# Vision transformer with two attention stages and a top-two expert layer

A Trainium2 kernel in raw Bass, and a series of changes to it. Each change is traced through the code, then its result is given.

The kernel embeds 64 images, padded to 66, as 22 tiles of three images (111 token rows each), applies two attention stages with layer norms, and adds a top-two mixture of eight experts to the residual held in `h`. Sync issues the loads and stores, the Tensor engine does matmuls and transposes into eight PSUM banks, Vector evacuates, normalises and gates, Scalar does `Exp`, `Gelu` and copies, and GPSIMD turns the statistics into `mean` and `rstd`. The attention stages are software pipelines over tiles with two-slot buffers such as `xn`, `qx`, `kt` and `vt`. The expert loop makes 8 times 11 blocks of two tiles, through `s_ps`, `ht` and `bank[0]` and `bank[1]`, with expert weights in two slots. Every order between engines, and the order between a DMA and its reader, comes from explicit semaphore counts.

## The inputs

The reference program's inputs, by name, type and shape:

~~~text
x: float32 [64, 3, 96, 96]
L0_tok_W: float32 [192, 768]
L0_tok_b: float32 [192]
L0_tok_class_token: float32 [1, 192]
L0_tok_pos_embedding: float32 [37, 192]
L0_attn_Wq: float32 [192, 192]
L0_attn_bq: float32 [192]
L0_attn_Wk: float32 [192, 192]
L0_attn_bk: float32 [192]
L0_attn_Wv: float32 [192, 192]
L0_attn_bv: float32 [192]
L0_ffn_ln1_g: float32 [192]
L0_ffn_ln1_b: float32 [192]
L0_ffn_qkv_w: float32 [192, 576]
L0_ffn_qkv_b: float32 [576]
L0_ffn_proj_w: float32 [192, 192]
L0_ffn_proj_b: float32 [192]
L0_ffn_ln2_g: float32 [192]
L0_ffn_ln2_b: float32 [192]
L0_ffn_gate_w: float32 [192, 8]
L0_ffn_w1: float32 [8, 192, 768]
L0_ffn_b1: float32 [8, 768]
L0_ffn_w2: float32 [8, 768, 192]
L0_ffn_b2: float32 [8, 192]
~~~

## The kernel

This version passes the check below.

~~~python
import numpy as np
import concourse.bass as bass
from concourse import mybir
from contextlib import ExitStack
IMAGES, CHANNELS, SIDE, PATCH = 64, 3, 96, 16
PER_SIDE = SIDE // PATCH
PATCHES = PER_SIDE * PER_SIDE
TOK = PATCHES + 1
DIM, HEADS = 192, 12
HD = DIM // HEADS
EXPERTS, HID = 8, 768
PIX = CHANNELS * PATCH * PATCH
P = 128
TI = 3
TT = TI * TOK
NT = -(-IMAGES // TI)
TAIL = (IMAGES - (NT - 1) * TI) * TOK
GT = 2
NG = NT // GT
KC = PIX // P
D1 = DIM - P
AUG = D1 + 4
SLOT = 32
SH = P // SLOT
MT = HEADS // SH
VW = HD + 1
BIG = float(2 ** 40)
EPS = 1e-5
RSTD_OPS = 8
HC = HID // P
BT = 2
BLK = BT * TT
NB = NT // BT
def inside(t, off):
    return not isinstance(t, int) or 0 <= t + off < NT
def build(nc, x, pos, tok_b, cls, w_emb, wqk_a, wqk_b, wv_a, wv_b, ln1, ln2, proj, gate, w1, b1, w2, b2,
          ident_in, aug_in, iota_in, out):
    f32 = mybir.dt.float32
    u32 = mybir.dt.uint32
    ALU, ACT, AX = mybir.AluOpType, mybir.ActivationFunctionType, mybir.AxisListType.X
    ctx = ExitStack()
    with ctx:
        def sb(name, shape, dt=f32):
            return ctx.enter_context(nc.sbuf_tensor(name, shape, dt))
        def sem(name):
            return ctx.enter_context(nc.semaphore(name))
        ident = sb("ident", [P, P])
        posb = sb("posb", [TT, DIM])
        bias_cls = sb("bias_cls", [TT, DIM])
        wemb = sb("wemb", [P, KC, DIM])
        wqka = sb("wqka", [P, 2, 2 * MT * P])
        wqkb = sb("wqkb", [AUG, 2, 2 * MT * P])
        wva = sb("wva", [P, 2, HEADS * VW])
        wvb = sb("wvb", [AUG, 2, HEADS * VW])
        lnw = sb("lnw", [P, 2, 4])
        projw = sb("projw", [P, 2, DIM])
        gatew = sb("gatew", [P, 2, EXPERTS])
        b2s = sb("b2s", [AUG, 2, DIM])
        iota = sb("iota", [TT, NT, EXPERTS])
        patches = sb("patches", [P, 2, GT, KC, TT])
        h = sb("h", [TT, NT, DIM])
        xall = sb("xall", [TT, NT, DIM])
        oall = sb("oall", [TT, NT, DIM])
        stats = sb("stats", [TT, 4, NT, 2, 3])
        mean = sb("mean", [TT, 4, NT])
        rstd = sb("rstd", [TT, 4, NT])
        gap = sb("gap", [TT, NT])
        half = sb("half", [TT, NT])
        xn = sb("xn", [TT, 2, DIM])
        xt_a = sb("xt_a", [P, 2, TT])
        xt_b = sb("xt_b", [AUG, 2, TT])
        qx = sb("qx", [P, 2, MT, SH, TT])
        kt = sb("kt", [P, 2, MT, TT])
        vt = sb("vt", [TT, 2, HEADS, VW])
        mx = sb("mx", [TT, MT, P])
        pt = sb("pt", [TT, HEADS, TT])
        rs = sb("rs", [TT, HEADS])
        onorm = sb("onorm", [TT, DIM])
        xnt_a = sb("xnt_a", [P, NT * TT])
        xnt_b = sb("xnt_b", [AUG, NT * TT])
        logits = sb("logits", [TT, NT, EXPERTS])
        first = sb("first", [TT, NT, EXPERTS])
        second = sb("second", [TT, NT, EXPERTS])
        gm = sb("gm", [TT, 4, NT])
        gates = sb("gates", [TT, NT, EXPERTS])
        w1s = sb("w1s", [P, 2, 2, HID])
        w2s = sb("w2s", [P, 2, HC, DIM])
        ht = sb("ht", [P, 1, HC, BLK])
        res = h
        bank = [ctx.enter_context(nc.psum_tensor(f"bank{i}", [P, 512], f32)) for i in range(5)]
        s_ps = ctx.enter_context(nc.psum_tensor("s_ps", [P, 3, 512], f32))
        allbanks = [b[:, :] for b in bank] + [s_ps[:, i, :] for i in range(3)]
        v_ps, q_ps, k_ps, o_ps, m_ps = bank
        consts = sem("consts")
        wemb_in, wqkv_in, late_in = sem("wemb_in"), sem("wqkv_in"), sem("late_in")
        x_in = [sem("x_in0"), sem("x_in1")]
        zeroed, posb_a, posb_ready = sem("zeroed"), sem("posb_a"), sem("posb_ready")
        half_set = sem("half_set")
        em_done, ea_done = sem("em_done"), sem("ea_done")
        block = ctx.enter_context(nc.Block())
        L = [dict((n, sem(f"{n}_{l}")) for n in (
            "stat", "rstd", "xn", "t_done", "xt", "q_done", "k_done", "v_done", "q_ready", "k_ready",
            "v_ready", "s_done", "max", "mt_done", "m_ready", "st_done", "exp", "av", "rec", "nrm", "norm"))
            for l in range(2)]
        x0, xstat, xrstd = sem("x0"), sem("xstat"), sem("xrstd")
        ot_done, ot_ready, pj_done, x2, x2stat, x2rstd, resd = (
            sem(n) for n in ("ot_done", "ot_ready", "pj_done", "x2", "x2stat", "x2rstd", "resd"))
        nn, nt_done, nt_ready, g_done, logits_in, gchain, gdiff, gexp = (
            sem(n) for n in ("nn", "nt_done", "nt_ready", "g_done", "logits_in", "gchain", "gdiff", "gexp"))
        w_in = [sem("w_in0"), sem("w_in1")]
        h_done, gelu, y_done, y_added, stored = (sem(n) for n in ("h_done", "gelu", "y_done", "y_added", "stored"))
        CONSTS = 16 * (1 + 2 * TI + 4)
        @block.sync
        def _(sp):
            def load_group(g, p):
                sp.dma_start(patches[:, p].rearrange("p g c t -> p (g c t)"),
                             x[bass.ds(g, 1), :, :].rearrange("a p n -> (a p) n")).then_inc(x_in[p], 16)
            load_group(0, 0)
            sp.dma_start(ident[:, :], ident_in).then_inc(consts, 16)
            sp.dma_start(wemb[:, :, :], w_emb.rearrange("(c p) d -> p c d", p=P)).then_inc(wemb_in, 16)
            load_group(1, 1)
            for i in range(TI):
                sp.dma_start(posb[i * TOK:(i + 1) * TOK, :], pos).then_inc(consts, 16)
            sp.dma_start(bias_cls[:, :], tok_b).then_inc(posb_a, 16)
            sp.wait_ge(posb_a, 16)
            for i in range(TI):
                sp.dma_start(bias_cls[i * TOK:i * TOK + 1, :], cls).then_inc(consts, 16)
            for i in range(2):
                sp.dma_start(xt_b[D1:AUG, i, :], aug_in[:, 0:TT]).then_inc(consts, 16)
            sp.dma_start(xnt_b[D1:AUG, :], aug_in).then_inc(consts, 16)
            sp.dma_start(iota[:, :, :], iota_in).then_inc(consts, 16)
            sp.dma_start(wqka[:, :, :], wqk_a.rearrange("l p n -> p l n")).then_inc(wqkv_in, 16)
            sp.dma_start(wqkb[:, :, :], wqk_b.rearrange("l p n -> p l n")).then_inc(wqkv_in, 16)
            sp.dma_start(wva[:, :, :], wv_a.rearrange("l p n -> p l n")).then_inc(wqkv_in, 16)
            sp.dma_start(wvb[:, :, :], wv_b.rearrange("l p n -> p l n")).then_inc(wqkv_in, 16)
            sp.dma_start(lnw[:, 0, :], ln1).then_inc(late_in, 16)
            sp.dma_start(lnw[:, 1, :], ln2).then_inc(late_in, 16)
            sp.dma_start(projw[:, 0, :], proj[0:P, :]).then_inc(late_in, 16)
            sp.dma_start(projw[0:D1 + 1, 1, :], proj[P:, :]).then_inc(late_in, 16)
            sp.dma_start(gatew[:, 0, :], gate[0:P, :]).then_inc(late_in, 16)
            sp.dma_start(gatew[0:D1, 1, :], gate[P:, :]).then_inc(late_in, 16)
            with sp.Fori(2, NG - 1, 2) as g:
                for p in range(2):
                    sp.wait_ge(em_done, (g + p - 1) * GT)
                    load_group(g + p, p)
            sp.wait_ge(em_done, (NG - 2) * GT)
            load_group(NG - 1, 0)
            def load_expert(e, p):
                sp.dma_start(w1s[:, p, 0, :], w1[e, 0:P, :]).then_inc(w_in[p], 16)
                sp.dma_start(w1s[0:D1, p, 1, :], w1[e, P:, :]).then_inc(w_in[p], 16)
                sp.dma_start(w1s[D1:D1 + 1, p, 1, :], b1[bass.ds(e, 1), :]).then_inc(w_in[p], 16)
                sp.dma_start(b2s[D1:D1 + 1, p, :], b2[bass.ds(e, 1), :]).then_inc(w_in[p], 16)
                sp.dma_start(w2s[:, p, :, :], w2[e].rearrange("(c p) d -> p c d", p=P)).then_inc(w_in[p], 16)
            for e in range(2):
                load_expert(e, e)
            with sp.Fori(2, EXPERTS - 1, 2) as e:
                for p in range(2):
                    sp.wait_ge(y_done, (e + (p - 1)) * NB)
                    load_expert(e + p, p)
            with sp.Fori(0, NT - 1) as t:
                sp.wait_ge(y_added, (EXPERTS - 1) * NT + t + 1)
                sp.dma_start(out[bass.ds(t, 1), :, :].rearrange("a t d -> (a t) d"),
                             res[:, bass.ds(t, 1), :].rearrange("p a d -> p (a d)")).then_inc(stored, 16)
            sp.wait_ge(y_added, EXPERTS * NT)
            sp.dma_start(out[NT - 1, 0:TAIL, :], res[0:TAIL, NT - 1, :]).then_inc(stored, 16)
            sp.wait_ge(stored, 16 * NT)
        @block.tensor
        def _(pe):
            def embed(g, p):
                pe.wait_ge(x_in[p], 8 * (g - p) + 16)
                for j in range(GT):
                    if not isinstance(g, int) or g >= 1:
                        pe.wait_ge(ea_done, g * GT + j - 1)
                    for c in range(KC):
                        last = nc.tensor.matmul(allbanks[6 + j % 2][0:TT, 0:DIM],
                                                patches[:, p, j, c, :], wemb[:, c, :],
                                                start=(c == 0), stop=(c == KC - 1))
                    last.then_inc(em_done, 1)
            pe.wait_ge(consts, CONSTS)
            pe.wait_ge(wemb_in, 16)
            embed(0, 0)
            with pe.Fori(1, NG - 1, 2) as g:
                embed(g, 1)
                embed(g + 1, 0)
            pe.wait_ge(wqkv_in, 64)
            for l in range(2):
                s = L[l]
                def tr(t, p):
                    pe.wait_ge(s["xn"], t + 1)
                    if not isinstance(t, int) or t >= 1:
                        pe.wait_ge(s["xt"], t)
                    nc.tensor.transpose(o_ps[:, 256:256 + TT], xn[:, p, 0:P], ident[0:TT, 0:TT])
                    nc.tensor.transpose(o_ps[0:D1, 384:384 + TT], xn[:, p, P:DIM],
                                        ident[0:TT, 0:TT]).then_inc(s["t_done"], 1)
                def qkv(t, p):
                    pe.wait_ge(s["xt"], t + 1)
                    for o, ps, name in ((0, q_ps, "q_done"), (MT, k_ps, "k_done")):
                        for m in range(MT):
                            c0 = (o + m) * P
                            nc.tensor.matmul(ps[:, m * TT:(m + 1) * TT], wqka[:, l, c0:c0 + P], xt_a[:, p, :],
                                             start=True, stop=False)
                            last = nc.tensor.matmul(ps[:, m * TT:(m + 1) * TT], wqkb[:, l, c0:c0 + P],
                                                    xt_b[:, p, :], start=False, stop=True)
                        last.then_inc(s[name], 1)
                    if not isinstance(t, int) or t >= 1:
                        pe.wait_ge(s["v_ready"], t)
                    nc.tensor.matmul(v_ps[0:TT, 0:HEADS * VW], xt_a[:, p, :], wva[:, l, :], start=True, stop=False)
                    nc.tensor.matmul(v_ps[0:TT, 0:HEADS * VW], xt_b[:, p, :], wvb[:, l, :], start=False,
                                     stop=True).then_inc(s["v_done"], 1)
                def scores(t, p):
                    pe.wait_ge(s["q_ready"], t + 1)
                    pe.wait_ge(s["k_ready"], t + 1)
                    for m in range(MT):
                        if not isinstance(t, int) or t >= 1:
                            pe.wait_ge(s["exp"], 3 * t - 2 + m)
                        for i in range(SH):
                            last = nc.tensor.matmul(s_ps[0:TT, m, i * TT:(i + 1) * TT], qx[:, p, m, i, :],
                                                    kt[:, p, m, :], start=True, stop=True)
                        last.then_inc(s["s_done"], 1)
                def max_t(t):
                    pe.wait_ge(s["max"], t + 1)
                    for m in range(MT):
                        last = nc.tensor.transpose(m_ps[:, m * TT:(m + 1) * TT], mx[:, m, :], ident[0:TT, 0:TT])
                    last.then_inc(s["mt_done"], 1)
                def scores_t(t, p):
                    pe.wait_ge(s["m_ready"], t + 1)
                    for m in range(MT):
                        nc.tensor.matmul(s_ps[0:TT, m, 0:SH * TT], kt[:, p, m, :],
                                         qx[:, p, m, :, :].rearrange("p i t -> p (i t)"),
                                         start=True, stop=True).then_inc(s["st_done"], 1)
                def attend(t, p):
                    pe.wait_ge(s["exp"], 3 * t + 3)
                    pe.wait_ge(s["v_ready"], t + 1)
                    if not isinstance(t, int) or t >= 1:
                        pe.wait_ge(s["norm"], t)
                    for hd in range(HEADS):
                        last = nc.tensor.matmul(o_ps[0:TT, hd * VW:(hd + 1) * VW], pt[:, hd, :], vt[:, p, hd, :],
                                                start=True, stop=True)
                    last.then_inc(s["av"], 1)
                def step(t, p):
                    scores(t, p)
                    if inside(t, 1):
                        qkv(t + 1, 1 - p)
                    max_t(t)
                    if inside(t, -1):
                        attend(t - 1, 1 - p)
                    if inside(t, 2):
                        tr(t + 2, p)
                    scores_t(t, p)
                tr(0, 0)
                tr(1, 1)
                qkv(0, 0)
                step(0, 0)
                with pe.Fori(1, NT - 4, 2) as t:
                    step(t, 1)
                    step(t + 1, 0)
                for t in range(NT - 3, NT):
                    step(t, t % 2)
                attend(NT - 1, 1)
            pe.wait_ge(late_in, 16 * 6)
            def oproj(t, p):
                pe.wait_ge(ot_ready, t + 1)
                if not isinstance(t, int) or t >= 2:
                    pe.wait_ge(x2, t - 1)
                nc.tensor.matmul(bank[2 + p][0:TT, 0:DIM], xt_a[:, p, :], projw[:, 0, :], start=True, stop=False)
                nc.tensor.matmul(bank[2 + p][0:TT, 0:DIM], xt_b[0:D1 + 1, p, :], projw[0:D1 + 1, 1, :],
                                 start=False, stop=True).then_inc(pj_done, 1)
            def pair(first, second):
                def two(t):
                    first(t + 1, 1)
                    second(t, 0)
                    first(t + 2, 0)
                    second(t + 1, 1)
                first(0, 0)
                two(0)
                with pe.Fori(2, NT - 3, 2) as t:
                    two(t)
                first(NT - 1, 1)
                second(NT - 2, 0)
                second(NT - 1, 1)
            def oproj_t(t, p):
                pe.wait_ge(nn, t + 1)
                if not isinstance(t, int) or t >= 2:
                    pe.wait_ge(ot_ready, t - 1)
                nc.tensor.transpose(bank[p][:, 0:TT], xn[:, p, 0:P], ident[0:TT, 0:TT])
                nc.tensor.transpose(bank[p][0:D1, P:P + TT], xn[:, p, P:DIM], ident[0:TT, 0:TT]).then_inc(ot_done, 1)
            pair(oproj_t, oproj)
            def n_t(t, p):
                pe.wait_ge(nn, NT + t + 1)
                if not isinstance(t, int) or t >= 2:
                    pe.wait_ge(nt_ready, t - 1)
                nc.tensor.transpose(bank[p][:, 0:TT], xn[:, p, 0:P], ident[0:TT, 0:TT])
                nc.tensor.transpose(bank[p][0:D1, P:P + TT], xn[:, p, P:DIM], ident[0:TT, 0:TT]).then_inc(nt_done, 1)
            def n_g(t, p):
                pe.wait_ge(nt_ready, t + 1)
                if not isinstance(t, int) or t >= 2:
                    pe.wait_ge(logits_in, t - 1)
                nc.tensor.matmul(bank[2 + p][0:TT, 0:EXPERTS], xt_a[:, p, :], gatew[:, 0, :], start=True, stop=False)
                nc.tensor.matmul(bank[2 + p][0:TT, 0:EXPERTS], xt_b[0:D1, p, :], gatew[0:D1, 1, :],
                                 start=False, stop=True).then_inc(g_done, 1)
            pair(n_t, n_g)
            def ex_h(col, p, n):
                if not isinstance(n, int) or n >= 1:
                    pe.wait_ge(gelu, n)
                for c in range(HC):
                    o = s_ps[:, c // 2, (c % 2) * BLK:(c % 2 + 1) * BLK]
                    nc.tensor.matmul(o, w1s[:, p, 0, c * P:(c + 1) * P], xnt_a[:, bass.ds(col, BLK)],
                                     start=True, stop=False)
                    last = nc.tensor.matmul(o, w1s[0:D1 + 1, p, 1, c * P:(c + 1) * P],
                                            xnt_b[0:D1 + 1, bass.ds(col, BLK)], start=False, stop=True)
                last.then_inc(h_done, 1)
            def ex_y(p, n):
                pe.wait_ge(gelu, n + 1)
                if not isinstance(n, int) or n >= 1:
                    pe.wait_ge(y_added, BT * n)
                for j in range(BT):
                    for c in range(HC):
                        nc.tensor.matmul(bank[j][0:TT, 0:DIM], ht[:, 0, c, j * TT:(j + 1) * TT],
                                         w2s[:, p, c, :], start=(c == 0), stop=False)
                    last = nc.tensor.matmul(bank[j][0:TT, 0:DIM], xt_b[D1:D1 + 1, 0, :], b2s[D1:D1 + 1, p, :],
                                            start=False, stop=True)
                last.then_inc(y_done, 1)
            with pe.Fori(0, EXPERTS - 1, 2) as e:
                for p in range(2):
                    with pe.Fori(0, NB) as b:
                        n = pe.snap((e + p) * NB + b)
                        col = pe.snap(b * BLK)
                        pe.wait_ge(w_in[p], 40 * e + 80)
                        ex_h(col, p, n)
                        ex_y(p, n)
        @block.vector
        def _(dve):
            V = nc.vector
            def emb_add(t, j):
                dve.wait_ge(em_done, t + 1)
                V.tensor_tensor(h[:, bass.ds(t, 1), :].rearrange("p a d -> p (a d)"),
                                allbanks[6 + j][0:TT, 0:DIM], posb[:, :], ALU.add).then_inc(ea_done, 1)
                tile_stats(h, t, 0, ea_done, L[0]["stat"])
            def tile_stats(src, t, which, written, stat_s):
                dve.wait_ge(written, t + 1)
                dve.wait_ge(zeroed, 2)
                V.bn_stats(stats[:, which, bass.ds(t, 1)].rearrange("p a h c -> p (a h c)"),
                           src[:, bass.ds(t, 1), :].rearrange("p a d -> p (a d)")).then_inc(stat_s, 1)
            def normalise(src, t, p, which, done):
                V.tensor_scalar(xn[:, p, :], src[:, bass.ds(t, 1), :].rearrange("p a d -> p (a d)"),
                                mean[:, which, bass.ds(t, 1)],
                                rstd[:, which, bass.ds(t, 1)], ALU.subtract, ALU.mult).then_inc(done, 1)
            V.memset(qx[:, :, :, :, :], 0.0).then_inc(zeroed, 1)
            V.memset(mx[:, :, :], 0.0).then_inc(zeroed, 1)
            dve.wait_ge(zeroed, 2)
            dve.wait_ge(consts, CONSTS)
            V.tensor_tensor(posb[:, :], posb[:, :], bias_cls[:, :], ALU.add).then_inc(posb_ready, 1)
            dve.wait_ge(posb_ready, 1)
            with dve.Fori(0, NT - 1, 2) as t:
                emb_add(t, 0)
                emb_add(t + 1, 1)
            dve.wait_ge(late_in, 16 * 6)
            for l in range(2):
                s = L[l]
                src, which = (h, 0) if l == 0 else (xall, 2)
                if l == 1:
                    dve.wait_ge(xrstd, RSTD_OPS)
                    with dve.Fori(0, NT) as t:
                        V.tensor_scalar(xall[:, bass.ds(t, 1), :].rearrange("p a d -> p (a d)"),
                                        h[:, bass.ds(t, 1), :].rearrange("p a d -> p (a d)"),
                                        mean[:, 1, bass.ds(t, 1)],
                                        rstd[:, 1, bass.ds(t, 1)], ALU.subtract, ALU.mult).then_inc(x0, 1)
                        tile_stats(xall, t, 2, x0, s["stat"])
                def ln(t, p):
                    normalise(src, t, p, which, s["xn"])
                def xt_ev(t, p):
                    dve.wait_ge(s["t_done"], t + 1)
                    if l == 0:
                        V.tensor_copy(xt_a[:, p, :], o_ps[:, 256:256 + TT])
                        V.tensor_copy(xt_b[0:D1, p, :], o_ps[0:D1, 384:384 + TT]).then_inc(s["xt"], 1)
                    else:
                        V.tensor_scalar(xt_a[:, p, :], o_ps[:, 256:256 + TT], lnw[:, 0, 0:1], lnw[:, 0, 1:2],
                                        ALU.mult, ALU.add)
                        V.tensor_scalar(xt_b[0:D1, p, :], o_ps[0:D1, 384:384 + TT], lnw[0:D1, 0, 2:3],
                                        lnw[0:D1, 0, 3:4], ALU.mult, ALU.add).then_inc(s["xt"], 1)
                def k_ev(t, p):
                    dve.wait_ge(s["k_done"], t + 1)
                    V.tensor_copy(kt[:, p, :, :].rearrange("p m t -> p (m t)"),
                                  k_ps[:, 0:MT * TT]).then_inc(s["k_ready"], 1)
                def v_ev(t, p):
                    dve.wait_ge(s["v_done"], t + 1)
                    if not isinstance(t, int) or t >= 2:
                        dve.wait_ge(s["av"], t - 1)
                    V.tensor_copy(vt[:, p, :, :].rearrange("p h d -> p (h d)"),
                                  v_ps[0:TT, 0:HEADS * VW]).then_inc(s["v_ready"], 1)
                def maxes(t):
                    for m in range(MT):
                        dve.wait_ge(s["s_done"], 3 * t + m + 1)
                        last = V.tensor_reduce(
                            mx[:, m, :].rearrange("p (i c) -> p i c", c=SLOT)[:, :, 0:1],
                            s_ps[0:TT, m, 0:SH * TT].rearrange("p (i t) -> p i t", t=TT), AX, ALU.max, negate=True)
                    last.then_inc(s["max"], 1)
                def take(t):
                    dve.wait_ge(s["av"], t + 1)
                    o = o_ps[0:TT, 0:HEADS * VW].rearrange("p (h d) -> p h d", d=VW)
                    V.reciprocal(rs[:, :], o[:, :, HD:VW].rearrange("p h a -> p (h a)")).then_inc(s["rec"], 1)
                    dve.wait_ge(s["rec"], t + 1)
                    tile = (onorm[:, :] if l == 0 else
                            oall[:, bass.ds(t, 1), :].rearrange("p a d -> p (a d)"))
                    V.tensor_tensor(tile.rearrange("p (h d) -> p h d", d=HD), o[:, :, 0:HD],
                                    rs[:, :].rearrange("p (h a) -> p h a", a=1).to_broadcast([TT, HEADS, HD]),
                                    ALU.mult).then_inc(s["norm"], 1)
                    if l == 0:
                        dve.wait_ge(s["norm"], t + 1)
                        ht_ = h[:, bass.ds(t, 1), :].rearrange("p a d -> p (a d)")
                        V.tensor_tensor(ht_, ht_, onorm[:, :], ALU.add).then_inc(s["nrm"], 1)
                        tile_stats(h, t, 1, s["nrm"], xstat)
                def step(t, p):
                    maxes(t)
                    if inside(t, 1):
                        k_ev(t + 1, 1 - p)
                        v_ev(t + 1, 1 - p)
                    if inside(t, 2):
                        xt_ev(t + 2, p)
                    if inside(t, -1):
                        take(t - 1)
                    if inside(t, 3):
                        ln(t + 3, 1 - p)
                dve.wait_ge(s["rstd"], RSTD_OPS)
                ln(0, 0)
                ln(1, 1)
                xt_ev(0, 0)
                ln(2, 0)
                xt_ev(1, 1)
                k_ev(0, 0)
                v_ev(0, 0)
                step(0, 0)
                with dve.Fori(1, NT - 4, 2) as t:
                    step(t, 1)
                    step(t + 1, 0)
                for t in range(NT - 3, NT):
                    step(t, t % 2)
                take(NT - 1)
            def pair(zero, first, second):
                def two(t):
                    first(t + 1, 1)
                    zero(t + 2, 0)
                    second(t, 0)
                    first(t + 2, 0)
                    zero(t + 3, 1)
                    second(t + 1, 1)
                zero(0, 0)
                zero(1, 1)
                first(0, 0)
                two(0)
                with dve.Fori(2, NT - 3, 2) as t:
                    two(t)
                first(NT - 1, 1)
                second(NT - 2, 0)
                second(NT - 1, 1)
            dve.wait_ge(L[1]["norm"], NT)
            def o_cp(t, p):
                V.tensor_copy(xn[:, p, :], oall[:, bass.ds(t, 1), :].rearrange("p a d -> p (a d)")).then_inc(nn, 1)
            def o_ev(t, p):
                dve.wait_ge(ot_done, t + 1)
                if not isinstance(t, int) or t >= 2:
                    dve.wait_ge(pj_done, t - 1)
                V.tensor_copy(xt_a[:, p, :], bank[p][:, 0:TT])
                V.tensor_copy(xt_b[0:D1, p, :], bank[p][0:D1, P:P + TT]).then_inc(ot_ready, 1)
            def o_add(t, p):
                dve.wait_ge(pj_done, t + 1)
                xs = xall[:, bass.ds(t, 1), :].rearrange("p a d -> p (a d)")
                V.tensor_tensor(xs, bank[2 + p][0:TT, 0:DIM], xs, ALU.add).then_inc(x2, 1)
                tile_stats(xall, t, 3, x2, x2stat)
                hs = h[:, bass.ds(t, 1), :].rearrange("p a d -> p (a d)")
                V.tensor_tensor(hs, hs, xs, ALU.add).then_inc(resd, 1)
            pair(o_cp, o_ev, o_add)
            dve.wait_ge(x2rstd, RSTD_OPS)
            def n_ln(t, p):
                normalise(xall, t, p, 3, nn)
            def n_ev(t, p):
                dve.wait_ge(nt_done, t + 1)
                if not isinstance(t, int) or t >= 2:
                    dve.wait_ge(g_done, t - 1)
                V.tensor_scalar(xt_a[:, p, :], bank[p][:, 0:TT], lnw[:, 1, 0:1], lnw[:, 1, 1:2], ALU.mult, ALU.add)
                V.tensor_scalar(xt_b[0:D1, p, :], bank[p][0:D1, P:P + TT], lnw[0:D1, 1, 2:3], lnw[0:D1, 1, 3:4],
                                ALU.mult, ALU.add)
                V.tensor_scalar(xnt_a[:, bass.ds(t * TT, TT)], bank[p][:, 0:TT], lnw[:, 1, 0:1], lnw[:, 1, 1:2],
                                ALU.mult, ALU.add)
                V.tensor_scalar(xnt_b[0:D1, bass.ds(t * TT, TT)], bank[p][0:D1, P:P + TT], lnw[0:D1, 1, 2:3],
                                lnw[0:D1, 1, 3:4], ALU.mult, ALU.add).then_inc(nt_ready, 1)
            def n_gate(t, p):
                dve.wait_ge(g_done, t + 1)
                V.tensor_copy(logits[:, bass.ds(t, 1), :].rearrange("p a e -> p (a e)"),
                              bank[2 + p][0:TT, 0:EXPERTS]).then_inc(logits_in, 1)
            dve.wait_ge(resd, NT)
            pair(n_ln, n_ev, n_gate)
            chained = [0]
            def link(ins):
                ins.then_inc(gchain, 1)
                chained[0] += 1
                dve.wait_ge(gchain, chained[0])
            def wide(a):
                return a.rearrange("p (t a) -> p t a", a=1).to_broadcast([TT, NT, EXPERTS])
            def find(onehot, top_):
                link(V.tensor_reduce(top_, logits[:, :, :], AX, ALU.max))
                link(V.tensor_tensor(onehot, logits[:, :, :], wide(top_), ALU.is_equal))
                link(V.tensor_scalar(onehot, onehot, -float(EXPERTS), float(EXPERTS), ALU.mult, ALU.add))
                link(V.tensor_tensor(onehot, onehot, iota[:, :, :], ALU.add))
                link(V.tensor_reduce(gm[:, 3, :], onehot, AX, ALU.min))
                link(V.tensor_tensor(onehot, iota[:, :, :], wide(gm[:, 3, :]), ALU.is_equal))
            dve.wait_ge(logits_in, NT)
            find(first[:, :, :], gm[:, 0, :])
            link(V.tensor_scalar(second[:, :, :], first[:, :, :], -1.0, 1.0, ALU.mult, ALU.add))
            link(V.tensor_tensor(logits[:, :, :], logits[:, :, :], second[:, :, :], ALU.mult))
            link(V.tensor_scalar(second[:, :, :], first[:, :, :], -3.0e38, None, ALU.mult))
            link(V.tensor_tensor(logits[:, :, :], logits[:, :, :], second[:, :, :], ALU.add))
            find(second[:, :, :], gm[:, 1, :])
            V.tensor_tensor(gm[:, 1, :], gm[:, 1, :], gm[:, 0, :], ALU.subtract).then_inc(gdiff, 1)
            dve.wait_ge(gexp, 1)
            link(V.tensor_scalar(gm[:, 0, :], gm[:, 1, :], 1.0, None, ALU.add))
            link(V.reciprocal(gm[:, 0, :], gm[:, 0, :]))
            link(V.tensor_tensor(gm[:, 1, :], gm[:, 1, :], gm[:, 0, :], ALU.mult))
            link(V.tensor_tensor(first[:, :, :], first[:, :, :], wide(gm[:, 0, :]), ALU.mult))
            link(V.tensor_tensor(second[:, :, :], second[:, :, :], wide(gm[:, 1, :]), ALU.mult))
            link(V.tensor_tensor(gates[:, :, :], first[:, :, :], second[:, :, :], ALU.add))
            with dve.Fori(0, EXPERTS) as e:
                with dve.Fori(0, NB) as b:
                    dve.wait_ge(y_done, e * NB + b + 1)
                    for j in range(BT):
                        hs = h[:, bass.ds(b * BT + j, 1), :].rearrange("p a d -> p (a d)")
                        g1 = gates[:, bass.ds(b * BT + j, 1), bass.ds(e, 1)].rearrange("p a e -> p (a e)")
                        V.scalar_tensor_tensor(out=hs, in0=bank[j][0:TT, 0:DIM], scalar=g1, in1=hs,
                                               op0=ALU.mult, op1=ALU.add).then_inc(y_added, 1)
        @block.scalar
        def _(act):
            A = nc.scalar
            act.wait_ge(zeroed, 2)
            for l in range(2):
                s = L[l]
                def q_ev(t, p):
                    act.wait_ge(s["q_done"], t + 1)
                    for i in range(SH):
                        last = A.copy(qx[i * SLOT:(i + 1) * SLOT, p, :, i, :],
                                      q_ps[i * SLOT:(i + 1) * SLOT, 0:MT * TT].rearrange("p (m t) -> p m t", t=TT))
                    last.then_inc(s["q_ready"], 1)
                def m_ev(t, p):
                    act.wait_ge(s["mt_done"], t + 1)
                    for i in range(SH):
                        last = A.copy(qx[i * SLOT:i * SLOT + 1, p, :, i, :],
                                      m_ps[i * SLOT:i * SLOT + 1, 0:MT * TT].rearrange("p (m t) -> p m t", t=TT))
                    last.then_inc(s["m_ready"], 1)
                def exps(t):
                    for m in range(MT):
                        act.wait_ge(s["st_done"], 3 * t + m + 1)
                        A.activation(pt[:, m * SH:(m + 1) * SH, :].rearrange("p h t -> p (h t)"),
                                     s_ps[0:TT, m, 0:SH * TT], ACT.Exp, scale=HD ** -0.5).then_inc(s["exp"], 1)
                def step(t, p):
                    if inside(t, 1):
                        q_ev(t + 1, 1 - p)
                    m_ev(t, p)
                    exps(t)
                q_ev(0, 0)
                step(0, 0)
                with act.Fori(1, NT - 4, 2) as t:
                    step(t, 1)
                    step(t + 1, 0)
                for t in range(NT - 3, NT):
                    step(t, t % 2)
            act.wait_ge(gdiff, 1)
            A.activation(gm[:, 1, :], gm[:, 1, :], ACT.Exp).then_inc(gexp, 1)
            with act.Fori(0, EXPERTS * NB) as n:
                act.wait_ge(h_done, n + 1)
                if True:
                    act.wait_ge(y_done, n)
                A.activation(ht[:, 0, :, :].rearrange("p (a c) t -> p a c t", c=2),
                             s_ps[:, :, 0:2 * BLK].rearrange("p a (c t) -> p a c t", c=2),
                             ACT.Gelu).then_inc(gelu, 1)
        @block.gpsimd
        def _(pool):
            pool.memset(half[:, :], -0.5).then_inc(half_set, 1)
            pool.wait_ge(half_set, 1)
            for which, stat_s, done in ((0, L[0]["stat"], L[0]["rstd"]), (1, xstat, xrstd),
                                        (2, L[1]["stat"], L[1]["rstd"]), (3, x2stat, x2rstd)):
                pool.wait_ge(stat_s, NT)
                def col(h_, c):
                    return stats[:, which, :, h_, c:c + 1].rearrange("p t a -> p (t a)")
                var = rstd[:, which, :]
                steps = (
                    lambda: pool.tensor_tensor(mean[:, which, :], col(0, 1), col(1, 1), ALU.add),
                    lambda: pool.tensor_scalar(mean[:, which, :], mean[:, which, :], 0.5, None, ALU.mult),
                    lambda: pool.tensor_tensor(gap[:, :], col(0, 1), mean[:, which, :], ALU.subtract),
                    lambda: pool.tensor_tensor(gap[:, :], gap[:, :], gap[:, :], ALU.mult),
                    lambda: pool.tensor_tensor(var, col(0, 2), col(1, 2), ALU.add),
                    lambda: pool.tensor_scalar(var, var, 1.0 / DIM, EPS, ALU.mult, ALU.add),
                    lambda: pool.tensor_tensor(var, var, gap[:, :], ALU.add),
                    lambda: pool.tensor_tensor(var, var, half[:, :], ALU.pow),
                )
                for n, op in enumerate(steps):
                    op().then_inc(done, 1)
                    if n + 1 < len(steps):
                        pool.wait_ge(done, n + 1)
def _slots(wa, ba, wb, bb):
    w = np.zeros((DIM + 4, 2, MT, SH, SLOT), np.float32)
    for n, (wm, bm) in enumerate(((wa, ba), (wb, bb))):
        w[:DIM, n, :, :, 4:4 + HD] = wm.reshape(DIM, MT, SH, HD)
        w[DIM, n, :, :, 4:4 + HD] = bm.reshape(MT, SH, HD)
    w[DIM, 1, :, :, 0] = 1.0
    for i in range(TI):
        w[DIM + 1 + i, 0, :, :, 1 + i] = 1.0
        w[DIM, 1, :, :, 1 + i] = -BIG
        w[DIM + 1 + i, 1, :, :, 1 + i] = BIG
    return w.reshape(DIM + 4, 2 * MT * P)
def _values(wm, bm):
    w = np.zeros((DIM + 4, HEADS, VW), np.float32)
    w[:DIM, :, :HD] = wm.reshape(DIM, HEADS, HD)
    w[DIM, :, :HD] = bm.reshape(HEADS, HD)
    w[DIM, :, HD] = 1.0
    return w.reshape(DIM + 4, HEADS * VW)
def kernel(**inputs):
    import concourse.bacc as bacc
    from concourse.bass_utils import run_bass_kernel_spmd
    a = {k: np.asarray(v) for k, v in inputs.items()}
    qkv_w = a["L0_ffn_qkv_w"].reshape(DIM, 3, DIM)
    qkv_b = a["L0_ffn_qkv_b"].reshape(3, DIM)
    qk = np.stack([_slots(a["L0_attn_Wq"].T, a["L0_attn_bq"], a["L0_attn_Wk"].T, a["L0_attn_bk"]),
                   _slots(qkv_w[:, 0], qkv_b[0], qkv_w[:, 1], qkv_b[1])])
    vv = np.stack([_values(a["L0_attn_Wv"].T, a["L0_attn_bv"]), _values(qkv_w[:, 2], qkv_b[2])])
    def ln(g, b):
        w = np.zeros((P, 4), np.float32)
        w[:, 0], w[:, 1] = g[:P], b[:P]
        w[:D1, 2], w[:D1, 3] = g[P:], b[P:]
        return w
    aug = np.zeros((4, NT * TT), np.float32)
    aug[0] = 1.0
    for i in range(TI):
        aug[1 + i] = np.tile(np.repeat(np.arange(TI) == i, TOK), NT)
    pt = a["x"].reshape(IMAGES, CHANNELS, PER_SIDE, PATCH, PER_SIDE, PATCH).transpose(0, 1, 2, 4, 3, 5)
    px = np.zeros((NT * TI, TOK, PIX), np.float32)
    px[:IMAGES, 1:] = pt.reshape(IMAGES, PATCHES, PIX)
    px = px.reshape(NG, GT, TT, KC, P).transpose(0, 4, 1, 3, 2).reshape(NG, P, GT * KC * TT)
    arrays = {
        "x": px, "pos": a["L0_tok_pos_embedding"],
        "tok_b": np.repeat(a["L0_tok_b"].reshape(1, DIM), TT, 0), "cls": a["L0_tok_class_token"],
        "w_emb": a["L0_tok_W"].T,
        "wqk_a": qk[:, :P], "wqk_b": qk[:, P:], "wv_a": vv[:, :P], "wv_b": vv[:, P:],
        "ln1": ln(a["L0_ffn_ln1_g"], a["L0_ffn_ln1_b"]), "ln2": ln(a["L0_ffn_ln2_g"], a["L0_ffn_ln2_b"]),
        "proj": np.concatenate([a["L0_ffn_proj_w"], a["L0_ffn_proj_b"].reshape(1, DIM)]),
        "gate": a["L0_ffn_gate_w"], "w1": a["L0_ffn_w1"], "b1": a["L0_ffn_b1"],
        "w2": a["L0_ffn_w2"], "b2": a["L0_ffn_b2"],
        "ident": np.eye(P, dtype=np.float32), "aug": aug,
        "iota": np.tile(np.arange(EXPERTS, dtype=np.float32), (TT, NT, 1)),
    }
    arrays = {k: np.ascontiguousarray(v) for k, v in arrays.items()}
    nc = bacc.Bacc("TRN2", target_bir_lowering=False, num_devices=1)
    args = [nc.dram_tensor(f"in_{k}", v.shape, mybir.dt.from_np(v.dtype), kind="ExternalInput").ap()
            for k, v in arrays.items()]
    out = nc.dram_tensor("out", (NT, TT, DIM), mybir.dt.float32, kind="ExternalOutput").ap()
    build(nc, *args, out)
    r = run_bass_kernel_spmd(nc, [{f"in_{k}": v for k, v in arrays.items()}], core_ids=[0])
    return r.results[0]["out"].reshape(NT * TT, DIM)[:IMAGES * TOK].reshape(IMAGES, TOK, DIM)
~~~

## The check

Each version is built for the chip and then run in the instruction-level simulator with its race detector on. The run must end, and the outputs must be finite and agree with the reference within bounds. A version can fail by a data race (a PSUM bank conflict among them), a semaphore race, a deadlock, NaN or inf, wrong values, a read of memory that it has not written, or a refusal by the build. The simulator fills memory that was never written with NaN and refuses most reads of bytes that still belong to an earlier tile.

## Change 1, to the kernel above

~~~diff
--- before.py
+++ after.py
@@ -95,7 +95,6 @@
         wemb_in, wqkv_in, late_in = sem("wemb_in"), sem("wqkv_in"), sem("late_in")
         x_in = [sem("x_in0"), sem("x_in1")]
         zeroed, posb_a, posb_ready = sem("zeroed"), sem("posb_a"), sem("posb_ready")
-        half_set = sem("half_set")
         em_done, ea_done = sem("em_done"), sem("ea_done")
         block = ctx.enter_context(nc.Block())
         L = [dict((n, sem(f"{n}_{l}")) for n in (
@@ -573,8 +572,8 @@
                              ACT.Gelu).then_inc(gelu, 1)
         @block.gpsimd
         def _(pool):
-            pool.memset(half[:, :], -0.5).then_inc(half_set, 1)
-            pool.wait_ge(half_set, 1)
+            pool.memset(half[:, :], -0.5).then_inc(posb_ready, 1)
+            pool.wait_ge(posb_ready, 2)
             for which, stat_s, done in ((0, L[0]["stat"], L[0]["rstd"]), (1, xstat, xrstd),
                                         (2, L[1]["stat"], L[1]["rstd"]), (3, x2stat, x2rstd)):
                 pool.wait_ge(stat_s, NT)
@@ -630,7 +629,7 @@
     aug[0] = 1.0
     for i in range(TI):
         aug[1 + i] = np.tile(np.repeat(np.arange(TI) == i, TOK), NT)
-    pt = a["x"].reshape(IMAGES, CHANNELS, PER_SIDE, PATCH, PER_SIDE, PATCH).transpose(0, 1, 2, 4, 3, 5)
+    pt = a["x"].reshape(IMAGES, CHANNELS, PER_SIDE, PATCH, PER_SIDE, PATCH).transpose(0, 2, 4, 1, 3, 5)
     px = np.zeros((NT * TI, TOK, PIX), np.float32)
     px[:IMAGES, 1:] = pt.reshape(IMAGES, PATCHES, PIX)
     px = px.reshape(NG, GT, TT, KC, P).transpose(0, 4, 1, 3, 2).reshape(NG, P, GT * KC * TT)
~~~

The change drops `half_set`, lets the memset of `half` and its wait use `posb_ready`, and reorders the axes of the host transpose that fills `px`. Two things are to be checked: whether the Vector wait `dve.wait_ge(posb_ready, 1)` ensures that the add into `posb` has finished before `emb_add` reads it, and whether each token's row of `px` holds the pixels the reference gives that token.

`posb_ready` has two incrementers. On Vector, the add of `bias_cls` into `posb` gives 1 and is issued behind `dve.wait_ge(zeroed, 2)` and `dve.wait_ge(consts, CONSTS)`, with `CONSTS` = 16 * 11 = 176. On GPSIMD, the memset of `half` gives 1 and stands first in its block with no wait in front. The memset can bring the count to 1 before the add completes, and `dve.wait_ge(posb_ready, 1)` accepts either source. The Trainium skill, "VectorE: DVE Perf Modes", says that the drain between two Vector instructions does not make a read after a write safe, and `em_done` counts only matmuls. So `emb_add` can read an unfinished `posb`: the wait is a semaphore race.

The new transpose gives row k of an image patch k in three channels. The removed order, which agrees with the reference, gives it three consecutive patches of one channel, and `w_emb` is unchanged. That is a second fault, but values are compared only after the program has ended, and the ambiguous wait stands ahead of the first embedding add.

Verdict: it fails with a semaphore race.

Result: the version failed with a semaphore race.

~~~text
SemaphoreRace: DVE (I-1308) waits for semaphore $108 posb_ready >= 1, which can be met by Pool (I-2421) (incremented it to 1) and also by DVE (I-1305) (incremented it to 2): on hardware the wait may pass after either.
~~~

## Change 2, to the kernel above

~~~diff
--- before.py
+++ after.py
@@ -325,7 +325,6 @@
                     with pe.Fori(0, NB) as b:
                         n = pe.snap((e + p) * NB + b)
                         col = pe.snap(b * BLK)
-                        pe.wait_ge(w_in[p], 40 * e + 80)
                         ex_h(col, p, n)
                         ex_y(p, n)
         @block.vector
~~~

The change removes the Tensor engine's wait on `w_in[p]` from the expert loop that calls `ex_h` and `ex_y`. Two things are to be checked: whether `ex_h` reads `w1s[:, p]` only after the loads of that expert have landed, and whether `ex_y` reads `w2s[:, p]` and `b2s[:, p]` only after their loads have landed.

`load_expert` issues five DMAs that add 16 each to `w_in[p]`, 80 per expert. In `ex_h` the Tensor engine waits for `gelu` at `n`, which asks for 0 at `n` = 0. Its earlier waits on loads are on `consts`, `wemb_in`, `x_in`, `wqkv_in` and `late_in`, whose DMAs Sync issues ahead of `load_expert(0, 0)`. The Trainium skill, "DMA: Bandwidth & Descriptors", says that a DMA's data has landed once its own full increment has arrived. So the first matmul of expert 0, which reads `w1s[:, p, 0, c * P:(c + 1) * P]` at p = 0 and c = 0, is unordered against the DMA into `w1s[:, p, 0, :]`: a data race.

`ex_y` waits for `gelu` and `y_added`. Scalar and Vector raise those after waiting on `h_done` and `y_done`, which come from the Tensor engine itself, so `w2s` and `b2s` are unprotected too. `ex_h` is issued first and meets the fault first. Expert 2 is loaded only once `y_done` reaches 11, while expert 1 computes, so later experts can compute with old weights.

Verdict: it fails with a data race.

Result: the version failed with a data race.

~~~text
RaceCondition: Single-core race (core 0)
READ(w1s) without proper synchronization with prior op WRITE(w1s) that updates w_in0 to 16, but this READ only waited on w_in0 >= 0. The prior op is SDMA packets on HWDGE queue of SP (qSPDynamicHW) engines 0,1,2,3,4,5,6,7,8,9,10,11,12,13,14,15 (#34 on engine 0).
Prior Instruction I-107 :  SP DMACopy out=[dt.float32@w1s_set:[[3072, 128], [1, 768]]] in=[dt.float32@in_w1_set:[[768, 128], [1, 768]]] queue=qSPDynamicHW mode=Copy oob_is_err=True cce_op=AluOpType.bypass single_packet=False ant_dge_precooked=True  update:S[w_in0]+=16
[cut]
~~~

## Change 3, to the kernel above

~~~diff
--- before.py
+++ after.py
@@ -564,10 +564,10 @@
                     step(t, t % 2)
             act.wait_ge(gdiff, 1)
             A.activation(gm[:, 1, :], gm[:, 1, :], ACT.Exp).then_inc(gexp, 1)
+            A.copy(gap[:, 0:1], ident[0:TT, 0:1]).then_inc(gelu, 1)
             with act.Fori(0, EXPERTS * NB) as n:
                 act.wait_ge(h_done, n + 1)
-                if True:
-                    act.wait_ge(y_done, n)
+                act.wait_ge(y_done, n + 1)
                 A.activation(ht[:, 0, :, :].rearrange("p (a c) t -> p a c t", c=2),
                              s_ps[:, :, 0:2 * BLK].rearrange("p a (c t) -> p a c t", c=2),
                              ACT.Gelu).then_inc(gelu, 1)
~~~

The change adds a Scalar copy into `gap` that increments `gelu` before the expert loop, and makes that loop wait for `y_done` at `n + 1`. Two things are to be checked: whether the wait on `gelu` at `n + 1` in `ex_y` ensures that block `n` of `ht` is written, and whether the wait on `gelu` in `ex_h` ensures that `s_ps` has been read before it is overwritten.

The copy into `gap` brings `gelu` to 1 before the expert loop, while `ex_y` still asks for `n + 1`. For block 0 that is 1, which the copy alone supplies, and `y_added` at `BT * 0` asks for 0. On Scalar, the first `Gelu` waits for `h_done` at 1 and `y_done` at 1. `y_done` gets its first increment from the last matmul of `ex_y` for block 0. So the order is `ex_h(0)`, `ex_y(0)`, then the first `Gelu`. The matmul of `ex_y(0)` reads `ht[:, 0, c, j * TT:(j + 1) * TT]` before the instruction that first fills `ht` can start, and the bytes it reads were never written.

`ex_h` asks for `gelu` at `n`. For block 1 that is 1, again the copy's increment, so `s_ps` can be overwritten while the first `Gelu`, released by `y_done` = 1, still reads it. This second fault lies behind the first, because `ex_h(1)` follows `ex_y(0)` in the Tensor engine's program and matmuls start in program order.

Verdict: it reads memory that it has not written, or goes out of bounds.

Result: the version read memory that it had not written, or went out of bounds.

~~~text
RuntimeError: Attempt to read data for sbuf tensor ht (id: 47) accessed memory that's uninitialized
~~~

## Change 4, to the kernel above

~~~diff
--- before.py
+++ after.py
@@ -630,7 +630,7 @@
     aug[0] = 1.0
     for i in range(TI):
         aug[1 + i] = np.tile(np.repeat(np.arange(TI) == i, TOK), NT)
-    pt = a["x"].reshape(IMAGES, CHANNELS, PER_SIDE, PATCH, PER_SIDE, PATCH).transpose(0, 1, 2, 4, 3, 5)
+    pt = a["x"].reshape(IMAGES, CHANNELS, PER_SIDE, PATCH, PER_SIDE, PATCH).transpose(0, 2, 4, 1, 3, 5)
     px = np.zeros((NT * TI, TOK, PIX), np.float32)
     px[:IMAGES, 1:] = pt.reshape(IMAGES, PATCHES, PIX)
     px = px.reshape(NG, GT, TT, KC, P).transpose(0, 4, 1, 3, 2).reshape(NG, P, GT * KC * TT)
~~~

The change reorders the axes of the host transpose that builds `pt`, so that the patch axes come before the channel axis when `px` is filled. Two things are to be checked: whether each token row of `px` holds the pixels the reference assigns to that token, and whether the order of the `PIX` elements within a row matches the rows of `w_emb`.

`a["x"]` is viewed as (image, channel, patch row, y, patch column, x), and `pt.reshape(IMAGES, PATCHES, PIX)` cuts each image into 36 rows of 768 consecutive elements, three blocks of 256 pixels. The removed order, which agrees with the reference, walks channel and then patch: block b of row k is flat block 3k + b, so row 1 holds patches 3, 4 and 5 of channel 0. The new order walks patch and then channel: row 1 holds channels 0, 1 and 2 of patch 1. The two agree only where 3k + b = 36b + k, which is k = 0 with b = 0 and k = 35 with b = 2. The other 106 of 108 blocks hold other pixels.

`px.reshape(NG, GT, TT, KC, P)` and `w_emb.rearrange("(c p) d -> p c d", p=P)` both place element c * 128 + p at the same chunk and partition, and y and x stay last. Element i of a row therefore still meets row i of `w_emb`, but in those 106 blocks it is the wrong pixel. Shapes and waits are untouched, so the program ends with wrong embeddings and wrong values in `out`.

Verdict: it gives wrong values.

Result: the version gave wrong values.

~~~text
output 0 (64, 37, 192): relative error 1.132e+00 (under 2e-2 is asked for); farthest at (16, 2, 159): -6.003011703491211 for 6.331998825073242
~~~

## Change 5, to the kernel above

~~~diff
--- before.py
+++ after.py
@@ -155,13 +155,13 @@
                 load_expert(e, e)
             with sp.Fori(2, EXPERTS - 1, 2) as e:
                 for p in range(2):
-                    sp.wait_ge(y_done, (e + (p - 1)) * NB)
+                    sp.wait_ge(y_done, (e + (p - 1)) * NB + 1)
                     load_expert(e + p, p)
             with sp.Fori(0, NT - 1) as t:
-                sp.wait_ge(y_added, (EXPERTS - 1) * NT + t + 1)
+                sp.wait_ge(y_added, (EXPERTS - 1) * NT + t + 2)
                 sp.dma_start(out[bass.ds(t, 1), :, :].rearrange("a t d -> (a t) d"),
                              res[:, bass.ds(t, 1), :].rearrange("p a d -> p (a d)")).then_inc(stored, 16)
-            sp.wait_ge(y_added, EXPERTS * NT)
+            sp.wait_ge(y_added, EXPERTS * NT + 1)
             sp.dma_start(out[NT - 1, 0:TAIL, :], res[0:TAIL, NT - 1, :]).then_inc(stored, 16)
             sp.wait_ge(stored, 16 * NT)
         @block.tensor
@@ -299,9 +299,10 @@
                 nc.tensor.matmul(bank[2 + p][0:TT, 0:EXPERTS], xt_b[0:D1, p, :], gatew[0:D1, 1, :],
                                  start=False, stop=True).then_inc(g_done, 1)
             pair(n_t, n_g)
+            nc.tensor.transpose(bank[4][0:TT, 0:TT], ident[0:TT, 0:TT], ident[0:TT, 0:TT]).then_inc(y_done, 1)
             def ex_h(col, p, n):
                 if not isinstance(n, int) or n >= 1:
-                    pe.wait_ge(gelu, n)
+                    pe.wait_ge(gelu, n + 1)
                 for c in range(HC):
                     o = s_ps[:, c // 2, (c % 2) * BLK:(c % 2 + 1) * BLK]
                     nc.tensor.matmul(o, w1s[:, p, 0, c * P:(c + 1) * P], xnt_a[:, bass.ds(col, BLK)],
@@ -310,9 +311,9 @@
                                             xnt_b[0:D1 + 1, bass.ds(col, BLK)], start=False, stop=True)
                 last.then_inc(h_done, 1)
             def ex_y(p, n):
-                pe.wait_ge(gelu, n + 1)
+                pe.wait_ge(gelu, n + 2)
                 if not isinstance(n, int) or n >= 1:
-                    pe.wait_ge(y_added, BT * n)
+                    pe.wait_ge(y_added, BT * n + 1)
                 for j in range(BT):
                     for c in range(HC):
                         nc.tensor.matmul(bank[j][0:TT, 0:DIM], ht[:, 0, c, j * TT:(j + 1) * TT],
@@ -518,10 +519,11 @@
             link(V.tensor_tensor(gm[:, 1, :], gm[:, 1, :], gm[:, 0, :], ALU.mult))
             link(V.tensor_tensor(first[:, :, :], first[:, :, :], wide(gm[:, 0, :]), ALU.mult))
             link(V.tensor_tensor(second[:, :, :], second[:, :, :], wide(gm[:, 1, :]), ALU.mult))
+            V.memset(gm[:, 2, :], 0.0).then_inc(y_added, 1)
             link(V.tensor_tensor(gates[:, :, :], first[:, :, :], second[:, :, :], ALU.add))
             with dve.Fori(0, EXPERTS) as e:
                 with dve.Fori(0, NB) as b:
-                    dve.wait_ge(y_done, e * NB + b + 1)
+                    dve.wait_ge(y_done, e * NB + b + 2)
                     for j in range(BT):
                         hs = h[:, bass.ds(b * BT + j, 1), :].rearrange("p a d -> p (a d)")
                         g1 = gates[:, bass.ds(b * BT + j, 1), bass.ds(e, 1)].rearrange("p a e -> p (a e)")
@@ -564,10 +566,10 @@
                     step(t, t % 2)
             act.wait_ge(gdiff, 1)
             A.activation(gm[:, 1, :], gm[:, 1, :], ACT.Exp).then_inc(gexp, 1)
+            A.copy(gap[:, 0:1], ident[0:TT, 0:1]).then_inc(gelu, 1)
             with act.Fori(0, EXPERTS * NB) as n:
                 act.wait_ge(h_done, n + 1)
-                if True:
-                    act.wait_ge(y_done, n)
+                act.wait_ge(y_done, n + 1)
                 A.activation(ht[:, 0, :, :].rearrange("p (a c) t -> p a c t", c=2),
                              s_ps[:, :, 0:2 * BLK].rearrange("p a (c t) -> p a c t", c=2),
                              ACT.Gelu).then_inc(gelu, 1)
~~~

The change adds one early increment each to `y_done`, `y_added` and `gelu`, from a transpose, a memset and a copy, and raises the waits on them by one. Two things are to be checked: whether every wait on these semaphores, in all engines, counts its extra increment, and whether `bank[4]`, `gm[:, 2, :]` and `gap` are free of other accesses when the added instructions write them.

`y_done` gets 1 from the transpose and then 88 from `ex_y`, 8 experts by 11 blocks. Its waits are `(e + (p - 1)) * NB + 1` on Sync, `e * NB + b + 2` on Vector and `n + 1` on Scalar, each one higher for the same block. `y_added` gets 1 from the memset and then 176 from the adds: `ex_y` asks for `BT * n + 1`, the stores for 156 + t, the last store for 177. `gelu` gets 1 from the copy, and `ex_h` and `ex_y` ask for `n + 1` and `n + 2`. Each extra increment comes from the engine that makes the others, ahead of them. For block 0 the extras alone meet the waits of `ex_h` on `gelu`, of the first `Gelu` on `y_done` and of `ex_y` on `y_added`, so nothing stalls.

`bank[4]` is `m_ps`. Scalar's last read of it is `m_ev` for tile 21, covered by the Tensor engine's wait for `m_ready` at 22. The expert loop uses `bank[0]`, `bank[1]` and `s_ps`. Gating uses rows 0, 1 and 3 of `gm`. GPSIMD's last use of `gap` precedes `x2rstd` = 8, which Vector awaits before `gdiff`, and Scalar awaits `gdiff` before the copy.

Verdict: it passes the check.

Result: the version passed the check.

## Change 6, to the kernel above

~~~diff
--- before.py
+++ after.py
@@ -518,6 +518,7 @@
             link(V.tensor_tensor(gm[:, 1, :], gm[:, 1, :], gm[:, 0, :], ALU.mult))
             link(V.tensor_tensor(first[:, :, :], first[:, :, :], wide(gm[:, 0, :]), ALU.mult))
             link(V.tensor_tensor(second[:, :, :], second[:, :, :], wide(gm[:, 1, :]), ALU.mult))
+            V.memset(gm[:, 2, :], 0.0).then_inc(y_added, 1)
             link(V.tensor_tensor(gates[:, :, :], first[:, :, :], second[:, :, :], ALU.add))
             with dve.Fori(0, EXPERTS) as e:
                 with dve.Fori(0, NB) as b:
~~~

The change adds a Vector memset of `gm[:, 2, :]` that increments `y_added` once before the expert loop. Two things are to be checked: whether the wait on `y_added` at `BT * n` in `ex_y` ensures that both banks have been read before they are overwritten, and whether the Sync waits on `y_added` ensure that each tile of `res` is final before its store to `out`.

`y_added` gets 1 from the memset, then 1 from each `scalar_tensor_tensor`, two per block, all from Vector's in-order queue. `ex_y` still asks for `BT * n`. For block 1 that is 2: the memset plus the add with j = 0 of block 0. That add read `bank[0]`, so the new writes to `bank[0]` are ordered. The add with j = 1, which reads `bank[1]`, would be the third increment, and the wait does not ask for it. The wait for `gelu` does not help, since the `Gelu` waits only for `h_done` and `y_done`. The Tensor engine can therefore write `bank[1]` for block 1 while Vector reads it for block 0. The Trainium skill, "PSUM — Partial Sum Buffer", says that two engines on one bank and quadrant collide without arbitration. This is a data race.

The Sync store of tile t asks for 154 + t + 1, which is now the memset plus 154 + t adds, so expert 7's add into tile t is missing. That second fault comes later, after seven experts, while the bank conflict stands at block 1 of expert 0.

Verdict: it fails with a data race.

Result: the version failed with a data race.

~~~text
PsumBankConflict: PSUM bank conflict (core 0): PE WRITE(bank1) and the earlier DVE READ(bank1) both use PSUM bank 1, partitions 0-31, and nothing orders them: the earlier instruction is DVE instruction #865 and engine PE is only synchronized with DVE instructions through #864. Two engines may not access one 2048-byte PSUM bank within the same 32-partition quadrant at the same time, reads included and whether or not their bytes overlap (here partitions 0-110 on DVE and 0-110 on PE): the bank is one single-ported RAM per partition and the hardware does not arbitrate. On trn2 the NEFF runs to completion and NRT reports TRAINIUM_NC_ERROR_TYPE_PSUM_COLLISION (NRT_EXEC_COMPLETED_WITH_ERR, code 1004), a colliding read can return corrupted data and a colliding Activation or DVE write is mostly dropped; measured for every pairing of a PE write, an Activation read or write and a DVE read or write in one block, clean across quadrants and across banks. Order the two with a semaphore wait, or put them on different banks. (neuron-cc's scheduler fences such pairs, in a pass concourse does not run; Tile serializes the accesses to each PSUM bank.)
[cut]
~~~

## Change 7, on top of change 5

~~~diff
--- before.py
+++ after.py
@@ -523,7 +523,7 @@
             link(V.tensor_tensor(gates[:, :, :], first[:, :, :], second[:, :, :], ALU.add))
             with dve.Fori(0, EXPERTS) as e:
                 with dve.Fori(0, NB) as b:
-                    dve.wait_ge(y_done, e * NB + b + 2)
+                    dve.wait_ge(y_done, e * NB + b + 1)
                     for j in range(BT):
                         hs = h[:, bass.ds(b * BT + j, 1), :].rearrange("p a d -> p (a d)")
                         g1 = gates[:, bass.ds(b * BT + j, 1), bass.ds(e, 1)].rearrange("p a e -> p (a e)")
~~~

The change lowers the Vector engine's wait on `y_done` in the expert loop from `e * NB + b + 2` to `e * NB + b + 1`. Two things are to be checked: whether that wait ensures that `ex_y` has finished `bank[j]` for the block before `scalar_tensor_tensor` reads it, and whether the `y_added` count in `ex_y` ensures that the banks are read before the next block overwrites them.

In the version it starts from, `y_done` gets 1 from the transpose before the expert loop and then 1 from `ex_y` per block. Vector's wait for block 0 of expert 0 is now `e * NB + b + 1` = 1, which the transpose alone meets. The `scalar_tensor_tensor` with j = 0 may then read `bank[0]` before `ex_y` has produced block 0, and what it finds is left from earlier stages, such as the `n_t` transposes.

On the other side, `ex_y` for block 0 asks for `gelu` at 2 and `y_added` at `BT * 0 + 1` = 1. The memset alone supplies that 1, and it lies ahead of the adds on Vector. So the Tensor engine's first matmul into `bank[0]` is ordered after the memset, not after the add that reads `bank[0]`. In general `BT * n + 1` covers the adds through iteration n - 1, while iteration n may already read the banks that `ex_y` for block n writes. Two engines share one bank and its quadrants with no order between them: a data race, with wrong sums in `h` as well.

Verdict: it fails with a data race.

Result: the version failed with a data race.

~~~text
PsumBankConflict: PSUM bank conflict (core 0): PE WRITE(bank0) and the earlier DVE READ(bank0) both use PSUM bank 0, partitions 0-31, and nothing orders them: the earlier instruction is DVE instruction #864 and engine PE is only synchronized with DVE instructions through #862. Two engines may not access one 2048-byte PSUM bank within the same 32-partition quadrant at the same time, reads included and whether or not their bytes overlap (here partitions 0-110 on DVE and 0-110 on PE): the bank is one single-ported RAM per partition and the hardware does not arbitrate. On trn2 the NEFF runs to completion and NRT reports TRAINIUM_NC_ERROR_TYPE_PSUM_COLLISION (NRT_EXEC_COMPLETED_WITH_ERR, code 1004), a colliding read can return corrupted data and a colliding Activation or DVE write is mostly dropped; measured for every pairing of a PE write, an Activation read or write and a DVE read or write in one block, clean across quadrants and across banks. Order the two with a semaphore wait, or put them on different banks. (neuron-cc's scheduler fences such pairs, in a pass concourse does not run; Tile serializes the accesses to each PSUM bank.)
[cut]
~~~

## Change 8, on top of change 5

~~~diff
--- before.py
+++ after.py
@@ -155,13 +155,13 @@
                 load_expert(e, e)
             with sp.Fori(2, EXPERTS - 1, 2) as e:
                 for p in range(2):
-                    sp.wait_ge(y_done, (e + (p - 1)) * NB + 1)
+                    sp.wait_ge(y_done, (e + (p - 1)) * NB)
                     load_expert(e + p, p)
             with sp.Fori(0, NT - 1) as t:
-                sp.wait_ge(y_added, (EXPERTS - 1) * NT + t + 2)
+                sp.wait_ge(y_added, (EXPERTS - 1) * NT + t + 1)
                 sp.dma_start(out[bass.ds(t, 1), :, :].rearrange("a t d -> (a t) d"),
                              res[:, bass.ds(t, 1), :].rearrange("p a d -> p (a d)")).then_inc(stored, 16)
-            sp.wait_ge(y_added, EXPERTS * NT + 1)
+            sp.wait_ge(y_added, EXPERTS * NT)
             sp.dma_start(out[NT - 1, 0:TAIL, :], res[0:TAIL, NT - 1, :]).then_inc(stored, 16)
             sp.wait_ge(stored, 16 * NT)
         @block.tensor
~~~

The change lowers by one the Sync engine's waits on `y_done` before `load_expert` and on `y_added` before the stores to `out`. Two things are to be checked: whether the wait on `y_done` ensures that the matmuls reading `w1s`, `w2s` and `b2s` have finished before the reload, and whether the waits on `y_added` ensure that each tile of `res` is final before its store.

In the version it starts from, the transpose gives `y_done` one increment ahead of the blocks. The first wait in the reload loop, at `e` = 2 and `p` = 0, is now `(2 + (0 - 1)) * 11` = 11. The transpose and blocks 0 to 9 of expert 0 make 11, so block 10 is not covered. Its `ex_h` comes after the last matmul of block 9 in the Tensor engine's program and reads `w1s[:, p, 0, c * P:(c + 1) * P]` with p = 0. `load_expert(e + p, p)` starts by writing `w1s[:, p, 0, :]` in the same slot. Sync is ordered only after the `ex_y` of block 9, so the DMA for expert 2 races with the first matmul of block 10. `w2s` and `b2s`, read later in that block, are exposed in the same way.

The stores ask for 154 + t + 1, which is the memset plus 154 + t adds, one short of expert 7's add into tile t. The last asks for 176 where 177 is complete. This second fault lies after the reloads in Sync's program, so the race on `w1s` is met first.

Verdict: it fails with a data race.

Result: the version failed with a data race.

~~~text
RaceCondition: Single-core race (core 0)
WRITE(w1s) without proper synchronization with prior op READ(w1s) which is PE instruction #2594, but this WRITE is only synchronized with PE instructions through #2593. The current op is SDMA packets on HWDGE queue of SP (qSPDynamicHW) engines 0,1,2,3,4,5,6,7,8,9,10,11,12,13,14,15 (#44 on engine 0).
Prior Instruction I-1205 :  PE Matmult out=[dt.float32@s_ps_set:[[1536, 128], [1, 222]]] in=[dt.float32@xnt_a_set:R[PE_tmp_1203][[2442, 128], [1, 222]], dt.float32@w1s_set:[[3072, 128], [1, 128]]] start_tensor_calc=True stop_tensor_calc=False tile_size=(128, 128) tile_position=(0, 0) 
[cut]
~~~
